# A change to a kernel

A Trainium2 kernel in raw Bass. Each change is traced through the code before it is run; then its result is given, and at the end why.

## The inputs

From the reference program:

~~~python
kernel_name = 'mk_cond_resid_d1_seqx_r2_7c2c72'
_drawn_inputs = setup_inputs
def setup_inputs(seed: int=0):
    np.random.seed(seed)
    _w = jnp.asarray
    def _rec_inputs():
        import jax
        import jax.numpy as jnp
        _rk = jax.random.key(seed)
        x = 7.22e-05 + 1 * jax.random.normal(jax.random.fold_in(_rk, 1), (32, 512, 512), jnp.float32)
        _lenS = 512 - jax.random.randint(jax.random.fold_in(_rk, 7), (32,), 0, max(1, 512 // 4) + 1, jnp.int32)
        _lenS2 = 512 - jax.random.randint(jax.random.fold_in(_rk, 8), (32,), 0, max(1, 512 // 4) + 1, jnp.int32)
        cond_512 = 0.0061147 + 1.02565 * jax.random.normal(jax.random.fold_in(_rk, 11), (32, 256), jnp.float32)
        return (x, cond_512)
    x, cond_512 = _rec_inputs()
    def _L0_cond_setup():
        import jax, jax.numpy as jnp
        import numpy as np
        import math
        HEAD_NUM = 16
        EPS = 1e-08
        def modulated_linear(x, s, aff_w, aff_b, w, b):
            style = s @ aff_w.T + aff_b
            w_mod = w[None, :, :] * style[:, None, :]
            demod = jax.lax.rsqrt(jnp.sum(w_mod * w_mod, axis=2) + EPS)
            w_mod = w_mod * demod[:, :, None]
            return jnp.einsum('bni,boi->bno', x, w_mod) + b
        key = jax.random.key(seed)
        ks = jax.random.split(key, 6)
        B, N, F, S = (8, 512, 512, 256)
        return {'x': jax.random.normal(ks[0], (B, N, F), dtype=jnp.float32), 's': jax.random.normal(ks[1], (B, S), dtype=jnp.float32), 'k_aff_w': jax.random.normal(ks[2], (F, S), dtype=jnp.float32) * 0.02, 'k_aff_b': jnp.ones((F,), dtype=jnp.float32), 'k_w': jax.random.normal(ks[3], (F, F), dtype=jnp.float32) * 0.02, 'k_b': jnp.zeros((F,), dtype=jnp.float32), 'o_aff_w': jax.random.normal(ks[4], (F, S), dtype=jnp.float32) * 0.02, 'o_aff_b': jnp.ones((F,), dtype=jnp.float32), 'o_w': jax.random.normal(ks[5], (F, F), dtype=jnp.float32) * 0.02, 'o_b': jnp.zeros((F,), dtype=jnp.float32)}
    _L0_cond_all = _L0_cond_setup()
    _L0_cond_in = {k: v for k, v in _L0_cond_all.items() if k in ('k_aff_w', 'k_aff_b', 'k_w', 'k_b', 'o_aff_w', 'o_aff_b', 'o_w', 'o_b')}
    del _L0_cond_all
    return {'x': x, 'cond_512': cond_512, 'L0_cond_k_aff_w': _L0_cond_in['k_aff_w'], 'L0_cond_k_aff_b': _L0_cond_in['k_aff_b'], 'L0_cond_k_w': _L0_cond_in['k_w'], 'L0_cond_k_b': _L0_cond_in['k_b'], 'L0_cond_o_aff_w': _L0_cond_in['o_aff_w'], 'L0_cond_o_aff_b': _L0_cond_in['o_aff_b'], 'L0_cond_o_w': _L0_cond_in['o_w'], 'L0_cond_o_b': _L0_cond_in['o_b']}
def setup_inputs(seed=0):
    import zlib
    import numpy as np
    out = dict(_drawn_inputs(seed))
    spreads = {'L0_cond_k_aff_b': (1.0, 0.2),
     'L0_cond_k_b': (0.0, 0.1),
     'L0_cond_o_aff_b': (1.0, 0.2),
     'L0_cond_o_b': (0.0, 0.1)}
    factors = {}
    for name, (base, spread) in spreads.items():
        noise = np.random.default_rng([zlib.crc32(name.encode()), seed]).standard_normal(out[name].shape)
        drawn = base * np.exp(spread * noise) if base else spread * noise
        out[name] = jnp.asarray(drawn.astype(out[name].dtype))
    for name, factor in factors.items():
        out[name] = (out[name] * factor).astype(out[name].dtype)
    return out
~~~

## The kernel

This version passes the check below.

~~~python
from contextlib import ExitStack
import concourse.bass as bass
from concourse import mybir
from concourse.alu_op_type import AluOpType as ALU
F32 = mybir.dt.float32
F32R = mybir.dt.float32r
ACT = mybir.ActivationFunctionType
AX_X = mybir.AxisListType.X
P = 128
B, N, F, S = 32, 512, 512, 256
H, D = 16, 32
C = F // P
HC = H // C
G = N // P
U = P // 8
Q = 4
SC = S // P
SLOTS = 4
SCALE = float(D) ** -0.5
EPS = 1e-8
DMA = 16
class Step:
    def __init__(self, lap, j, m=None):
        self.lap, self.j, self.m = lap, j, m
        self.t, self.k, self.sv, self.cd = (m is None or back <= m < B + back for back in range(4))
    def batch(self, back):
        return self.lap * SLOTS + (self.j - back)
    def times(self, per, back, more=0):
        return self.lap * (SLOTS * per) + (per * (self.j - back) + more)
    def first(self, steps):
        return self.m is not None and self.m < steps
def wait(eng, sem, value):
    if not isinstance(value, int) or value > 0:
        eng.wait_ge(sem, value)
def run_steps(eng, step, setup):
    for m in range(SLOTS):
        if m < len(setup):
            setup[m]()
        step(Step(m // SLOTS, m % SLOTS, m))
    with eng.Fori(1, B // SLOTS) as lap:
        for j in range(SLOTS):
            step(Step(lap, j))
    for m in range(B, B + 3):
        step(Step(m // SLOTS, m % SLOTS, m))
def build(nc, x, cond_t, k_aff_t, k_aff_b, k_w_t, k_b, o_aff_t, o_aff_b, o_w_t, o_b, ident_in, mask_in, out, demod_dram):
    x_v = x.rearrange("b (g p) i -> b p g i", p=P)
    out_v = out.rearrange("b (g p) o -> b g p o", p=P)
    with ExitStack() as ctx:
        def sb(name, shape, dtype=F32):
            return ctx.enter_context(nc.sbuf_tensor(name, shape, dtype))
        ident = sb("ident", [P, P])
        mask = sb("mask", [P, 32])
        wk = sb("wk", [P, 2, C, F], F32R)
        wo = sb("wo", [P, 2, C, F], F32R)
        o_bias = sb("o_bias", [P, F])
        k_bias = sb("k_bias", [P, C])
        factors = sb("factors", [P, B, 3 * C])
        cur = sb("cur", [P, SLOTS, 3 * C])
        demod_o = sb("demod_o", [P, F])
        xs = sb("xs", [P, SLOTS, G, F])
        xt = sb("xt", [P, 2, C, N], F32R)
        ks = sb("ks", [P, C, N])
        kt_in = sb("kt_in", [P, H, P])
        kt = sb("kt", [P, P, H])
        vs = sb("vs", [P, U, P])
        sm = sb("sm", [P, 2, 512])
        pr = sb("pr", [P, 2, 512])
        mx = sb("mx", [P, 2, U])
        den = sb("den", [P, 2, U])
        rden = sb("rden", [P, 2, U])
        pq = sb("pq", [P, 2, 512])
        pt = sb("pt", [P, G, U, P])
        ot = sb("ot", [P, H, P])
        oc = sb("oc", [P, C, N])
        os_ = sb("os_", [P, 2, C, N], F32R)
        yo = sb("yo", [P, 2, F])
        names = """style_in ident_in_sb wk_in rest_in wo_in demod_stored demod_row x_ready0 x_ready1 x_ready2 x_ready3 kt_landed
             oc_landed stored0 stored1 stored2 stored3
            style_k_ps var_k_ps style_o_ps var_o_ps wk_squared wo_squared wk_hi wo_hi wk_lo wo_lo
            root_k root_o link_k link_o zeroed
            xt_ps k_ps v_ps s_ps av_ps o_ps
            cur_style_k cur_demod_k cur_style_o kt_ready xt_hi xt_lo ks_ready vs_ready exp_ready ot_ready os_hi os_lo
            s_read max_ready shifted sum_ready inv_ready prob_ready turned pt_ready yo_ready
            x_bias_ready out_ready""".split()
        s = {name: ctx.enter_context(nc.semaphore(name)) for name in names}
        x_ready = [s[f"x_ready{j}"] for j in range(SLOTS)]
        stored = [s[f"stored{j}"] for j in range(SLOTS)]
        def bank_pair(name):
            return ctx.enter_context(nc.psum_tensor(name, [P, 2, 512], F32))
        ps_t = bank_pair("ps_t")
        ps_p = bank_pair("ps_p")
        ps_s = bank_pair("ps_s")
        ps_a = bank_pair("ps_a")
        stage_k = pt[:, :, :, :].rearrange("p g u f -> p (g u f)")
        wk_t = stage_k[:, 0:C * F].rearrange("p (c f) -> p c f", c=C)
        wk_sq = stage_k[:, C * F:2 * C * F].rearrange("p (c f) -> p c f", c=C)
        aff_k = stage_k[:, 2 * C * F:(2 * C + SC) * F].rearrange("p (k f) -> p k f", k=SC)
        wo_t = oc
        wo_sq = ot[:, :, :].rearrange("p h t -> p (h t)").rearrange("p (c f) -> p c f", c=C)
        aff_o = vs[:, :, :].rearrange("p u f -> p (u f)")[:, 0:SC * F].rearrange("p (k f) -> p k f", k=SC)
        var_o, tmp_o, inv_o = pr[0:B, 0, :], pr[0:B, 1, :], demod_o[0:B, :]
        small = yo[:, :, :].rearrange("p a f -> p (a f)")
        var_k, inv_k, tmp_k = (small[:, C * B * n:C * B * n + C * B] for n in range(3))
        style_sq = small[:, 3 * C * B:5 * C * B].rearrange("p (m c b) -> p m c b", m=2, c=C)
        cond = small[:, 5 * C * B:(5 * C + SC) * B].rearrange("p (c b) -> p c b", c=SC)
        aff_b = small[:, (5 * C + SC) * B:(5 * C + SC) * B + 2 * C].rearrange("p (m c) -> p m c", m=2)
        block = ctx.enter_context(nc.Block())
        @block.sync
        def _(sp):
            def early(value):
                if not isinstance(value, int):
                    sp.lower_val(value)
                return value
            def address(ap):
                early(ap.offset * 4)
                return ap
            def step(st):
                j = st.j
                if st.cd:
                    early(st.times(4, 3))
                    sp.wait_ge(s["ot_ready"], st.times(4, 3, 4))
                    wait(sp, s["os_hi"], st.times(4, 3))
                    wait(sp, s["os_lo"], st.times(4, 3))
                    for g in range(G):
                        for hh in range(HC):
                            sp.dma_start(oc[32 * hh:32 * hh + 32, :, P * g:P * g + P],
                                         ot[32 * g:32 * g + 32, hh:H:HC, :]).then_inc(s["oc_landed"], DMA)
                    row = address(demod_dram[st.batch(3), :].partition_broadcast(P))
                    wait(sp, s["yo_ready"], st.times(4, 3))
                    sp.dma_start(demod_o[:, :], row).then_inc(s["demod_row"], DMA)
                if st.t:
                    x_next = address(x_v[st.batch(0)])
                    if not st.first(SLOTS):
                        sp.wait_ge(stored[j], st.lap * (G * DMA))
                    sp.dma_start(xs[:, j, :, :], x_next).then_inc(x_ready[j], DMA)
                if st.k:
                    early(st.times(4, 1))
                    sp.wait_ge(s["ks_ready"], st.times(4, 1, 4))
                    wait(sp, s["kt_ready"], st.times(4, 1))
                    for hh in range(HC):
                        for g in range(G):
                            sp.dma_start(kt_in[32 * g:32 * g + 32, hh:H:HC, :],
                                         ks[32 * hh:32 * hh + 32, :, P * g:P * g + P]).then_inc(s["kt_landed"], DMA)
                if st.cd:
                    for g in range(G):
                        rows = address(out_v[st.batch(3), g])
                        sp.wait_ge(s["out_ready"], st.times(4, 3, g + 1))
                        sp.dma_start(rows, xs[:, (j - 3) % SLOTS, g, :]).then_inc(stored[(j - 3) % SLOTS], DMA)
            def load(pairs, sem):
                for src, dst in pairs:
                    sp.dma_start(dst, src).then_inc(s[sem], DMA)
            def setup_k():
                load(((cond_t.rearrange("(c p) b -> p c b", p=P), cond),
                      (k_aff_t.rearrange("(c p) i -> p c i", p=P), aff_k),
                      (k_aff_b, aff_b[:, 0, :])), "style_in")
                load(((k_w_t.rearrange("(c p) o -> p c o", p=P), wk_t),
                      (k_b, k_bias[:, :])), "wk_in")
                load(((ident_in, ident[:, :]),), "ident_in_sb")
            def setup_rest():
                load(((mask_in, mask[:, :]),
                      (o_b.partition_broadcast(P), o_bias[:, :])), "rest_in")
                load(((o_w_t.rearrange("(c p) o -> p c o", p=P), wo_t[:, :, :]),
                      (o_aff_t.rearrange("(c p) i -> p c i", p=P), aff_o),
                      (o_aff_b, aff_b[:, 1, :])), "wo_in")
            def store_demod():
                sp.wait_ge(s["link_o"], 7)
                sp.dma_start(demod_dram, inv_o).then_inc(s["demod_stored"], DMA)
                sp.wait_ge(s["demod_stored"], DMA)
            run_steps(sp, step, [setup_k, setup_rest, store_demod])
            for j in range(SLOTS):
                sp.wait_ge(stored[j], (B // SLOTS) * G * DMA)
        @block.tensor
        def _(pe):
            def attention_out(st, k):
                if k == 0:
                    pe.wait_ge(s["vs_ready"], st.times(4, 3, 4))
                    pe.wait_ge(s["pt_ready"], st.times(4, 3, 4))
                wait(pe, s["ot_ready"], st.times(4, 3, k - 1))
                for ul in range(4):
                    for g in range(G):
                        u = 4 * k + ul
                        last = nc.tensor.matmul(ps_a[32 * g:32 * g + 32, k % 2, P * ul:P * ul + P],
                                                vs[:, u, 32 * g:32 * g + 32], pt[:, g, u, :],
                                                start=True, stop=True)
                last.then_inc(s["av_ps"], 1)
            def v_rows(st, k):
                if k < 2 and (st.m is None or st.m <= B):
                    wait(pe, s["xt_lo"], st.times(4, 1, 3 + k))
                else:
                    wait(pe, s["vs_ready"], st.times(4, 2, k - 1))
                for ul in range(4):
                    u = 4 * k + ul
                    last = nc.tensor.transpose(ps_t[:, k % 2, P * ul:P * ul + P],
                                               kt[:, 8 * u:8 * u + 8, :].rearrange("p t h -> p (t h)"), ident[:, :])
                last.then_inc(s["v_ps"], 1)
            def scores_wait(st, g):
                if g == 0:
                    pe.wait_ge(s["kt_ready"], st.times(4, 2, 4))
                wait(pe, s["s_read"], st.times(4, 2, g - 1))
            def scores(st, g):
                for u in range(U):
                    for q in range(Q):
                        t = 8 * u + 2 * q
                        rows = kt[32 * g:32 * g + 32, t:t + 2, :].rearrange("p t h -> p (t h)")
                        last = nc.tensor.matmul(ps_s[32 * q:32 * q + 32, g % 2, 32 * u:32 * u + 32], rows, rows,
                                                start=True, stop=True)
                last.then_inc(s["s_ps"], 1)
            def x_transposes(st, c):
                if c == 0:
                    pe.wait_ge(x_ready[st.j], (st.lap + 1) * DMA)
                if c >= 2:
                    pe.wait_ge(s["xt_lo"], st.times(4, 0, c - 1))
                elif st.sv:
                    pe.wait_ge(s["vs_ready"], st.times(4, 2, 3 + c))
                else:
                    wait(pe, s["xt_lo"], st.times(4, 1, 3 + c))
                for g in range(G):
                    last = nc.tensor.transpose(ps_t[:, c % 2, P * g:P * g + P],
                                               xs[:, st.j, g, P * c:P * c + P], ident[:, :])
                last.then_inc(s["xt_ps"], 1)
            def product(bank, weight, w_cols, data, d_cols, weight_stationary, split_until=None):
                terms = [(a, b, i) for i in range(C) for a, b in ((0, 0), (0, 1), (1, 0))]
                for n, (a, b, i) in enumerate(terms):
                    w, d = weight[:, a, i, w_cols], data[:, b, i, d_cols]
                    if split_until and n % 3 == 0:
                        lo_ready, count = split_until
                        pe.wait_ge(lo_ready, count(i + 1))
                    stationary, moving = (w, d) if weight_stationary else (d, w)
                    last = nc.tensor.matmul(bank, stationary, moving, start=(n == 0), stop=(n == len(terms) - 1))
                return last
            def k_projection(st, c):
                if c >= 2:
                    pe.wait_ge(s["ks_ready"], st.times(4, 1, c - 1))
                elif st.first(4):
                    wait(pe, s["ks_ready"], st.times(4, 2, 3 + c))
                else:
                    pe.wait_ge(s["yo_ready"], st.times(4, 4, 3 + c))
                product(ps_p[:, c % 2, :], wk, slice(P * c, P * c + P), xt, slice(0, N), True,
                        (s["xt_lo"], lambda n: st.times(4, 1, n)) if c == 0 else None).then_inc(s["k_ps"], 1)
            def o_projection(st, g):
                if g < 2 and st.k:
                    pe.wait_ge(s["ks_ready"], st.times(4, 1, 3 + g))
                else:
                    wait(pe, s["yo_ready"], st.times(4, 3, g - 1))
                product(ps_p[:, g % 2, :], wo, slice(0, F), os_, slice(P * g, P * g + P), False,
                        (s["os_lo"], lambda n: st.times(4, 3, n)) if g == 0 else None).then_inc(s["o_ps"], 1)
            def step(st):
                if st.k:
                    k_projection(st, 0)
                if st.cd:
                    for k in range(4):
                        if st.sv and k == 3:
                            scores_wait(st, 0)
                        attention_out(st, k)
                elif st.sv:
                    scores_wait(st, 0)
                for g in range(4):
                    if st.sv:
                        scores(st, g)
                        if g < G - 1:
                            scores_wait(st, g + 1)
                        v_rows(st, g)
                    if st.k and g < C - 1:
                        k_projection(st, g + 1)
                for g in range(4):
                    if st.cd:
                        o_projection(st, g)
                    if st.t:
                        x_transposes(st, g)
            def styles(aff, bank, sem):
                for c in range(C):
                    for k in range(SC):
                        last = nc.tensor.matmul(bank[:, B * c:B * c + B], aff[:, k, P * c:P * c + P], cond[:, k, :],
                                                start=(k == 0), stop=(k == SC - 1))
                last.then_inc(s[sem], 1)
            def setup_k():
                pe.wait_ge(s["style_in"], 3 * DMA)
                styles(aff_k, ps_s[:, 0, :], "style_k_ps")
                pe.wait_ge(s["link_k"], 2)
                pe.wait_ge(s["wk_squared"], 1)
                for c in range(C):
                    for k in range(C):
                        last = nc.tensor.matmul(ps_s[:, 1, B * c:B * c + B], wk_sq[:, k, P * c:P * c + P],
                                                style_sq[:, 0, k, :], start=(k == 0), stop=(k == C - 1))
                last.then_inc(s["var_k_ps"], 1)
                pe.wait_ge(s["ident_in_sb"], DMA)
            def split_k():
                pe.wait_ge(s["wk_lo"], 1)
            def setup_o():
                pe.wait_ge(s["wo_in"], 3 * DMA)
                styles(aff_o, ps_a[:, 0, :], "style_o_ps")
                pe.wait_ge(s["link_o"], 2)
                pe.wait_ge(s["wo_squared"], 1)
                for k in range(C):
                    last = nc.tensor.matmul(ps_a[0:B, 1, :], style_sq[:, 1, k, :], wo_sq[:, k, :],
                                            start=(k == 0), stop=(k == C - 1))
                last.then_inc(s["var_o_ps"], 1)
                pe.wait_ge(s["wo_lo"], 1)
            run_steps(pe, step, [setup_k, split_k, setup_o])
        @block.scalar
        def _(act):
            def kt_rows(st, k):
                if k == 0:
                    act.wait_ge(s["kt_landed"], st.times(H * DMA, 2, H * DMA))
                    wait(act, s["s_ps"], st.times(4, 2))
                    wait(act, s["v_ps"], st.times(4, 2))
                nc.scalar.activation(kt[:, 32 * k:32 * k + 32, :],
                                     kt_in[:, :, 32 * k:32 * k + 32].rearrange("p h t -> p t h"),
                                     ACT.Copy).then_inc(s["kt_ready"], 1)
            def out_columns(st, k):
                if k == 0:
                    wait(act, s["oc_landed"], st.times(H * DMA, 3))
                act.wait_ge(s["av_ps"], st.times(4, 3, k + 1))
                nc.scalar.activation(ot[:, :, 32 * k:32 * k + 32],
                                     ps_a[:, k % 2, :].rearrange("p (t h) -> p h t", h=H),
                                     ACT.Copy).then_inc(s["ot_ready"], 1)
            def v_out(st, k):
                if k == 0:
                    wait(act, s["av_ps"], st.times(4, 2))
                act.wait_ge(s["v_ps"], st.times(4, 2, k + 1))
                nc.scalar.activation(vs[:, 4 * k:4 * k + 4, :], ps_t[:, k % 2, :].rearrange("p (u f) -> p u f", u=4),
                                     ACT.Copy).then_inc(s["vs_ready"], 1)
            def exps(st, g):
                act.wait_ge(s["shifted"], st.times(4, 2, g + 1))
                wait(act, s["turned"], st.times(4, 2, g - 1))
                nc.scalar.activation(pr[:, g % 2, :], sm[:, g % 2, :], ACT.Exp, scale=SCALE).then_inc(s["exp_ready"], 1)
            def spread(st, g):
                if g == 0:
                    wait(act, s["av_ps"], st.times(4, 2))
                act.wait_ge(s["turned"], st.times(4, 2, g + 1))
                for q in range(Q):
                    rows = slice(32 * q, 32 * q + 32)
                    last = nc.scalar.activation(pt[rows, g, :, 32 * q:32 * q + 32],
                                                pq[rows, g % 2, :].rearrange("p (u f) -> p u f", u=U), ACT.Copy)
                last.then_inc(s["pt_ready"], 1)
            def k_out(st, c):
                if c == 0:
                    act.wait_ge(s["cur_demod_k"], st.times(1, 1, 1))
                    wait(act, s["kt_landed"], st.times(H * DMA, 1))
                act.wait_ge(s["k_ps"], st.times(4, 1, c + 1))
                slot = (st.j - 1) % SLOTS
                nc.scalar.activation(ks[:, c, :], ps_p[:, c % 2, :], ACT.Identity, bias=k_bias[:, c:c + 1],
                                     scale=cur[:, slot, C + c:C + c + 1]).then_inc(s["ks_ready"], 1)
            def os_high(st, c):
                if c == 0:
                    act.wait_ge(s["cur_style_o"], st.times(1, 3, 1))
                    act.wait_ge(s["oc_landed"], st.times(H * DMA, 3, H * DMA))
                    wait(act, s["o_ps"], st.times(4, 3))
                slot = (st.j - 3) % SLOTS
                nc.scalar.activation(os_[:, 0, c, :], oc[:, c, :], ACT.Copy,
                                     scale=cur[:, slot, 2 * C + c:2 * C + c + 1]).then_inc(s["os_hi"], 1)
            def x_high(st, c):
                if c == 0:
                    act.wait_ge(s["cur_style_k"], st.times(1, 0, 1))
                    wait(act, s["k_ps"], st.times(4, 0))
                act.wait_ge(s["xt_ps"], st.times(4, 0, c + 1))
                nc.scalar.activation(xt[:, 0, c, :], ps_t[:, c % 2, :], ACT.Copy,
                                     scale=cur[:, st.j, c:c + 1]).then_inc(s["xt_hi"], 1)
            def current(st, back, sem):
                cols = {"cur_style_k": 0, "cur_demod_k": C, "cur_style_o": 2 * C}[sem]
                nc.scalar.activation(cur[:, (st.j - back) % SLOTS, cols:cols + C],
                                     factors[:, st.batch(back), cols:cols + C], ACT.Copy).then_inc(s[sem], 1)
            def step(st):
                if st.t:
                    current(st, 0, "cur_style_k")
                if st.k:
                    current(st, 1, "cur_demod_k")
                if st.cd:
                    current(st, 3, "cur_style_o")
                if st.sv:
                    kt_rows(st, 0)
                for k in range(4):
                    if st.sv and k < 3:
                        kt_rows(st, k + 1)
                for k in range(4):
                    if st.cd:
                        out_columns(st, k)
                if st.k:
                    k_out(st, 0)
                for g in range(4):
                    if st.sv:
                        v_out(st, g)
                        exps(st, g)
                    if st.cd and g == 2:
                        for c in range(C):
                            os_high(st, c)
                    if st.k and g < C - 1:
                        k_out(st, g + 1)
                    if st.sv and 0 < g < 3:
                        spread(st, g - 1)
                if st.t:
                    x_high(st, 0)
                    if not st.cd:
                        x_high(st, 1)
                if st.sv:
                    spread(st, 2)
                if st.t:
                    if st.cd:
                        x_high(st, 1)
                    x_high(st, 2)
                if st.sv:
                    spread(st, 3)
                if st.t:
                    x_high(st, 3)
            def setup_k():
                act.wait_ge(s["wk_in"], 2 * DMA)
                nc.scalar.activation(wk_sq, wk_t, ACT.Square).then_inc(s["wk_squared"], 1)
                nc.scalar.activation(wk[:, 0, :, :], wk_t, ACT.Copy).then_inc(s["wk_hi"], 1)
                act.wait_ge(s["link_k"], 3)
                nc.scalar.activation(tmp_k, var_k, ACT.Sqrt).then_inc(s["root_k"], 1)
            def demod_k_ready():
                act.wait_ge(s["link_k"], 8)
            def setup_o():
                act.wait_ge(s["wo_in"], 3 * DMA)
                nc.scalar.activation(wo_sq, wo_t[:, :, :], ACT.Square).then_inc(s["wo_squared"], 1)
                nc.scalar.activation(wo[:, 0, :, :], wo_t[:, :, :], ACT.Copy).then_inc(s["wo_hi"], 1)
                act.wait_ge(s["link_o"], 3)
                nc.scalar.activation(tmp_o, var_o, ACT.Sqrt).then_inc(s["root_o"], 1)
                act.wait_ge(s["zeroed"], 1)
            run_steps(act, step, [setup_k, demod_k_ready, setup_o])
        @block.vector
        def _(dve):
            def scores_in(st, g):
                r = g % 2
                blocks = sm[:, r, :].rearrange("p (u f) -> p u f", u=U)
                dve.wait_ge(s["s_ps"], st.times(4, 2, g + 1))
                wait(dve, s["exp_ready"], st.times(4, 2, g - 1))
                nc.vector.tensor_tensor(blocks, ps_s[:, r, :].rearrange("p (u f) -> p u f", u=U),
                                        mask[:, :].unsqueeze(1).to_broadcast([P, U, 32]), ALU.add).then_inc(s["s_read"], 1)
                dve.wait_ge(s["s_read"], st.times(4, 2, g + 1))
                nc.vector.tensor_reduce(mx[:, r, :], blocks, AX_X, ALU.max).then_inc(s["max_ready"], 1)
            def probabilities(st, g):
                r = g % 2
                blocks = pr[:, r, :].rearrange("p (u f) -> p u f", u=U)
                dve.wait_ge(s["exp_ready"], st.times(4, 2, g + 1))
                nc.vector.tensor_reduce(den[:, r, :], blocks, AX_X, ALU.add).then_inc(s["sum_ready"], 1)
                dve.wait_ge(s["sum_ready"], st.times(4, 2, g + 1))
                nc.vector.reciprocal(rden[:, r, :], den[:, r, :]).then_inc(s["inv_ready"], 1)
                dve.wait_ge(s["inv_ready"], st.times(4, 2, g + 1))
                nc.vector.tensor_tensor(blocks, blocks, rden[:, r, :].unsqueeze(2).to_broadcast([P, U, 32]),
                                        ALU.mult).then_inc(s["prob_ready"], 1)
                dve.wait_ge(s["prob_ready"], st.times(4, 2, g + 1))
                wait(dve, s["pt_ready"], st.times(4, 2, g - 1))
                nc.vector.transpose(pq[:, r, :], pr[:, r, :]).then_inc(s["turned"], 1)
            def os_low(st, c):
                slot = (st.j - 3) % SLOTS
                dve.wait_ge(s["os_hi"], st.times(4, 3, c + 1))
                nc.vector.scalar_tensor_tensor(
                    out=os_[:, 1, c, :], in0=oc[:, c, :], scalar=cur[:, slot, 2 * C + c:2 * C + c + 1],
                    in1=os_[:, 0, c, :].bitcast(F32), op0=ALU.mult, op1=ALU.subtract).then_inc(s["os_lo"], 1)
            def demodulated(st, g):
                if g == 0:
                    dve.wait_ge(s["demod_row"], st.times(DMA, 3, DMA))
                wait(dve, s["out_ready"], st.times(4, 3, g - 1))
                dve.wait_ge(s["o_ps"], st.times(4, 3, g + 1))
                nc.vector.tensor_tensor(yo[:, g % 2, :], ps_p[:, g % 2, :], demod_o[:, :], ALU.mult).then_inc(s["yo_ready"], 1)
            def x_low(st, c):
                dve.wait_ge(s["xt_hi"], st.times(4, 0, c + 1))
                nc.vector.scalar_tensor_tensor(out=xt[:, 1, c, :], in0=ps_t[:, c % 2, :], scalar=cur[:, st.j, c:c + 1],
                                               in1=xt[:, 0, c, :].bitcast(F32), op0=ALU.mult,
                                               op1=ALU.subtract).then_inc(s["xt_lo"], 1)
            def step(st):
                if st.sv:
                    scores_in(st, 0)
                    scores_in(st, 1)
                    probabilities(st, 0)
                    scores_in(st, 2)
                    probabilities(st, 1)
                if st.cd:
                    for c in range(C):
                        os_low(st, c)
                if st.sv:
                    scores_in(st, 3)
                if st.t and not st.cd:
                    x_low(st, 0)
                if st.sv:
                    probabilities(st, 2)
                if st.cd:
                    demodulated(st, 0)
                    if st.t:
                        x_low(st, 0)
                    demodulated(st, 1)
                elif st.t:
                    x_low(st, 1)
                if st.sv:
                    probabilities(st, 3)
                if st.t and st.cd:
                    x_low(st, 1)
                if st.cd:
                    demodulated(st, 2)
                if st.t:
                    x_low(st, 2)
                    x_low(st, 3)
                if st.cd:
                    demodulated(st, 3)
            def style(m, bank, sem):
                dst = factors[:, :, 2 * m * C:(2 * m + 1) * C].rearrange("p b c -> p c b")
                nc.vector.tensor_tensor(dst, bank[:, 0:C * B].rearrange("p (c b) -> p c b", c=C),
                                        aff_b[:, m, :].unsqueeze(2).to_broadcast([P, C, B]), ALU.add).then_inc(s[sem], 1)
                dve.wait_ge(s[sem], 1)
                nc.vector.tensor_tensor(style_sq[:, m, :, :], dst, dst, ALU.mult).then_inc(s[sem], 1)
            def inverse_root(var, inv, tmp, sem, root):
                dve.wait_ge(s[root], 1)
                nc.vector.reciprocal(inv, tmp).then_inc(s[sem], 1)
                dve.wait_ge(s[sem], 4)
                nc.vector.tensor_tensor(tmp, inv, inv, ALU.mult).then_inc(s[sem], 1)
                dve.wait_ge(s[sem], 5)
                nc.vector.scalar_tensor_tensor(out=tmp, in0=tmp, scalar=-0.5, in1=var,
                                               op0=ALU.mult, op1=ALU.mult).then_inc(s[sem], 1)
                dve.wait_ge(s[sem], 6)
                nc.vector.scalar_tensor_tensor(out=inv, in0=tmp, scalar=1.5, in1=inv,
                                               op0=ALU.add, op1=ALU.mult).then_inc(s[sem], 1)
            def setup_k():
                dve.wait_ge(s["style_k_ps"], 1)
                style(0, ps_s[:, 0, :], "link_k")
                dve.wait_ge(s["wk_hi"], 1)
                nc.vector.tensor_tensor(wk[:, 1, :, :], wk_t, wk[:, 0, :, :].bitcast(F32),
                                        ALU.subtract).then_inc(s["wk_lo"], 1)
                dve.wait_ge(s["var_k_ps"], 1)
                nc.vector.tensor_scalar(var_k, ps_s[:, 1, 0:C * B], EPS, None, ALU.add).then_inc(s["link_k"], 1)
                inverse_root(var_k, inv_k, tmp_k, "link_k", "root_k")
                dve.wait_ge(s["link_k"], 7)
                nc.vector.tensor_copy(factors[:, :, C:2 * C].rearrange("p b c -> p c b"),
                                      inv_k.rearrange("p (c b) -> p c b", c=C)).then_inc(s["link_k"], 1)
            def setup_o():
                dve.wait_ge(s["style_o_ps"], 1)
                style(1, ps_a[:, 0, :], "link_o")
                dve.wait_ge(s["wo_hi"], 1)
                nc.vector.tensor_tensor(wo[:, 1, :, :], wo_t[:, :, :], wo[:, 0, :, :].bitcast(F32),
                                        ALU.subtract).then_inc(s["wo_lo"], 1)
                dve.wait_ge(s["var_o_ps"], 1)
                nc.vector.tensor_scalar(var_o, ps_a[0:B, 1, :], EPS, None, ALU.add).then_inc(s["link_o"], 1)
                inverse_root(var_o, inv_o, tmp_o, "link_o", "root_o")
                dve.wait_ge(s["rest_in"], 2 * DMA)
            run_steps(dve, step, [setup_k, lambda: None, setup_o])
        @block.gpsimd
        def _(pool):
            def shift(st, g):
                r = g % 2
                blocks = sm[:, r, :].rearrange("p (u f) -> p u f", u=U)
                pool.wait_ge(s["max_ready"], st.times(4, 2, g + 1))
                nc.gpsimd.tensor_tensor(blocks, blocks, mx[:, r, :].unsqueeze(2).to_broadcast([P, U, 32]),
                                        ALU.subtract).then_inc(s["shifted"], 1)
            def step(st):
                if st.sv:
                    for g in range(G):
                        shift(st, g)
                if st.cd:
                    for g in range(G):
                        if g == 0:
                            pool.wait_ge(s["x_bias_ready"], st.times(1, 3, 1))
                        pool.wait_ge(s["yo_ready"], st.times(4, 3, g + 1))
                        rows = xs[:, (st.j - 3) % SLOTS, g, :]
                        nc.gpsimd.tensor_tensor(rows, rows, yo[:, g % 2, :], ALU.add).then_inc(s["out_ready"], 1)
                if st.t:
                    pool.wait_ge(s["xt_ps"], st.times(4, 0, 4))
                    rows = xs[:, st.j, :, :]
                    nc.gpsimd.tensor_tensor(rows, rows, o_bias[:, :].unsqueeze(1).to_broadcast([P, G, F]),
                                            ALU.add).then_inc(s["x_bias_ready"], 1)
            def setup_bias():
                pool.wait_ge(s["rest_in"], 2 * DMA)
            def setup_zeros():
                pool.wait_ge(s["wk_lo"], 1)
                pool.wait_ge(s["var_k_ps"], 1)
                nc.gpsimd.memset(pt[:, :, :, :], 0.0).then_inc(s["zeroed"], 1)
            run_steps(pool, step, [setup_bias, setup_zeros])
def kernel(x, cond_512, L0_cond_k_aff_w, L0_cond_k_aff_b, L0_cond_k_w, L0_cond_k_b,
           L0_cond_o_aff_w, L0_cond_o_aff_b, L0_cond_o_w, L0_cond_o_b):
    import numpy as np
    import concourse.bacc as bacc
    from concourse.bass_utils import run_bass_kernel_spmd
    def columns(v):
        return np.ascontiguousarray(np.asarray(v).reshape(C, P).T)
    token = np.arange(P)[:, None] % 32 // H
    arrays = {
        "x": np.ascontiguousarray(x),
        "cond_t": np.ascontiguousarray(np.asarray(cond_512).T),
        "k_aff_t": np.ascontiguousarray(np.asarray(L0_cond_k_aff_w).T),
        "k_aff_b": columns(L0_cond_k_aff_b),
        "k_w_t": np.ascontiguousarray(np.asarray(L0_cond_k_w).T),
        "k_b": columns(L0_cond_k_b),
        "o_aff_t": np.ascontiguousarray(np.asarray(L0_cond_o_aff_w).T),
        "o_aff_b": columns(L0_cond_o_aff_b),
        "o_w_t": np.ascontiguousarray(np.asarray(L0_cond_o_w).T),
        "o_b": np.ascontiguousarray(L0_cond_o_b),
        "ident": np.eye(P, dtype=np.float32),
        "mask": np.where(token == np.arange(32)[None, :] // H, 0.0, -1e30).astype(np.float32),
    }
    nc = bacc.Bacc("TRN2", target_bir_lowering=False, num_devices=1)
    args = [nc.dram_tensor(f"in_{name}", a.shape, F32, kind="ExternalInput").ap() for name, a in arrays.items()]
    out = nc.dram_tensor("out", (B, N, F), F32, kind="ExternalOutput").ap()
    demod_dram = nc.dram_tensor("demod_dram", (B, F), F32, kind="Internal").ap()
    build(nc, *args, out, demod_dram)
    got = run_bass_kernel_spmd(nc, [{f"in_{k}": a for k, a in arrays.items()}], core_ids=[0])
    return got.results[0]["out"]
~~~

## The check

Each version is built for the chip and then run in the instruction-level simulator with its race detector on. The run must end, and the outputs must be finite and agree with the reference within bounds. A version can fail by a data race, a semaphore race, a deadlock, NaN or inf, wrong values, a read of memory that it has not written, or a refusal by the build. The simulator fills memory that was never written with NaN and refuses most reads of bytes that still belong to an earlier tile.

## Change 1, to the kernel above

~~~diff
--- before.py
+++ after.py
@@ -367,12 +367,13 @@
                     current(st, 1, "cur_demod_k")
                 if st.cd:
                     current(st, 3, "cur_style_o")
-                if st.sv:
-                    kt_rows(st, 0)
+                if st.k and st.sv:
+                    for k in range(4):
+                        kt_rows(st, k)
                 for k in range(4):
-                    if st.sv and k < 3:
-                        kt_rows(st, k + 1)
-                for k in range(4):
+                    if st.sv and not st.k and k == 3:
+                        for n in range(4):
+                            kt_rows(st, n)
                     if st.cd:
                         out_columns(st, k)
                 if st.k:
@@ -380,6 +381,8 @@
                 for g in range(4):
                     if st.sv:
                         v_out(st, g)
+                        if st.t and not st.cd and g == 3:
+                            x_high(st, 0)
                         exps(st, g)
                     if st.cd and g == 2:
                         for c in range(C):
@@ -389,7 +392,8 @@
                     if st.sv and 0 < g < 3:
                         spread(st, g - 1)
                 if st.t:
-                    x_high(st, 0)
+                    if st.cd or not st.sv:
+                        x_high(st, 0)
                     if not st.cd:
                         x_high(st, 1)
                 if st.sv:
~~~

### Trace

1. The diff edits only `step` on the scalar queue.
 - Hunk 1a: `if st.sv: kt_rows(st, 0)` plus the loop giving rows 1 to 3 becomes four calls under `if st.k and st.sv`. Touches `kt`, `kt_in`, `kt_ready` and the waits on `kt_landed`, `s_ps`, `v_ps`.
 - Hunk 1b: with `st.sv and not st.k`, the four calls stand inside the out_columns loop at `k == 3`. Neighbours: `ot`, `ps_a`, `av_ps`, `ot_ready`.
 - Hunk 2: `x_high(st, 0)` is added after `v_out(st, 3)` and before `exps(st, 3)` when `st.t and not st.cd` within `st.sv`. Touches `xt`, `ps_t` bank 0, `cur`, `xt_hi`.
 - Hunk 3: the old `x_high(st, 0)` is guarded by `st.cd or not st.sv`.

2. Flags by step: t holds for m = 0..31, k for 1..32, sv for 2..33, cd for 3..34. For the hardware loop `m is None` makes all four true. So m=2 is t,k,sv; m=3..31 all; m=32 k,sv,cd; m=33 sv,cd; m=34 cd.

3. Hunk 1a, number of calls. m=2, the loop laps and m=32 have k and sv, so rows 0,1,2,3 are issued first, which is the old order exactly. Inside the loop `not st.k` is False, so nothing is issued twice. m=0, 1, 34 issue none, as before. Only m=33 has sv without k, and there the inner loop gives rows 0..3 once. `kt_ready` totals stay 4 per sv step, 128 at the end.

4. Hunk 1b at m=33 (lap 8, j=1). Scalar order: out_columns 0, 1, 2, then kt_rows 0..3, then out_columns 3. Could the tensor queue wait for kt before producing what out_columns 2 needs? Its code: `if st.sv and k == 3: scores_wait(st, 0)`, then `attention_out(st, 3)`. times(4,2) = 128 + 4·(1−2) = 124; times(4,3) = 128 − 8 = 120. attention_out 0, 1, 2 come before scores_wait; they need `vs_ready` and `pt_ready` at 124 (from m=32) and `ot_ready` at 119, 120, 121.
 out_columns 0 raises ot_ready to 121 on av_ps 121, so attention_out 2 runs and av_ps reaches 123. out_columns 2 passes with ot_ready 123. kt_rows then raises kt_ready to 128, scores_wait asks 128, and attention_out 3 (ot_ready 122) raises av_ps to 124, so out_columns 3 passes. No cycle here.

5. The waits of the moved kt_rows at m=33. Row 0 asks `kt_landed` ≥ times(256, 2, 256) = 32·256 = 8192, `s_ps` ≥ 124 and `v_ps` ≥ 124. The landing DMAs are issued by the sync queue at m=32 under `st.k`, after ks_ready 128 and kt_ready 124. kt_ready after m=32 is 4·31 = 124, from calls that still run early at m=32. s_ps and v_ps at 124 are the previous step's last matmul and transpose increments. None of these depends on out_columns 3 of m=33, and with the s_ps and v_ps waits the row writes to kt come after every earlier reader.

6. Did an out_columns call depend on kt_rows running earlier? At m=33 out_columns 0 waits `oc_landed` ≥ times(256, 3) = 7680, meaning the DMAs that read the old `ot` have landed, and `av_ps` for its own bank. Both are direct. Bank reuse in ps_a is guarded by ot_ready in attention_out, one bank per parity. The sync queue's cd part waits ot_ready 124, reached after out_columns 3. Nothing on that path needed kt_ready earlier; the suspicion of a lost implied order does not hold.

7. Hunks 2 and 3, number of calls. m=0 and m=1: not sv, so the late x_high 0 runs. m=2: t, sv, not cd, so the early call runs at g=3 and the late one is skipped. m=3..31 and the loop: cd, late call only. x_high increments stay one per column in order 0..3, so `xt_hi` values keep meaning.

8. m=2 (lap 0, j=2): can x_high 0 stall exps 3 into a cycle? It waits cur_style_k 3, `k_ps` ≥ 8 and `xt_ps` ≥ 9. The tensor queue must finish scores 3, v_rows 3, k_projection 3 and x_transposes 0.
 - scores 3 needs s_read 2, given by scores_in 1 at the start of the vector step.
 - v_rows 3 needs vs_ready 2, from v_out 1.
 - k_projection 1, 2, 3 need ks_ready 4, 5, 6; k_out 0 and k_out 1 precede v_out 2 on the scalar queue and give 5 and 6.
 - x_transposes 0 needs x_ready2 at 16 and vs_ready 3, from v_out 2.
 None of these needs exps 3. So x_high 0 is met; before it v_out 3 only needed v_ps 4.

9. The vector queue at m=2: scores_in 0, 1, probabilities 0, scores_in 2, probabilities 1, scores_in 3, `x_low(st, 0)`, probabilities 2. scores_in 3 needs s_ps 4 and exp_ready 2; x_low 0 needs xt_hi 9, now from the early call. exps 3 needs shifted 4 (Pool, after max_ready 4 from scores_in 3, ahead of x_low 0) and turned 2 (probabilities 1). probabilities 2 needs exp_ready 3, and its transpose pt_ready 1 from spread 0, issued at g=1. Then x_high 1 (xt_ps 10, from x_transposes 1 after vs_ready 4) frees x_low 1, spread 2 follows turned 3, and x_transposes 2 and 3 follow xt_lo 9 and 10. The chain closes.

10. Races of the early x_high 0. It writes `xt[:, 0, 0, :]`, whose readers are this step's k_projections, covered by `wait(act, s["k_ps"], st.times(4, 0))` = 8, and the previous x_low, finished before those projections by the xt_lo wait in projection 0. It reads ps_t bank 0, written by x_transposes 0, covered by xt_ps 9; the Trainium skill warns that two engines on one PSUM bank and quadrant at once raise a collision. x_transposes 1 writes bank 1, x_transposes 2 re-enters bank 0 only at xt_lo 9, and x_low 0 reads it only at xt_hi 9. v_out 3 read bank 1. No overlap.

11. Did a reader use xt_hi as proof that exps 3 was done? pr row 1 is read by probabilities 3 after its own exp_ready 4; sm row 1 is rewritten at m=3 by scores_in 1 after exp_ready 4. exps 3's write to pr row 1 follows turned 2. Each has its own wait, so the swap removes no cover.

12. Weighing: no operand, shape, space or arithmetic changes, and every call occurs once. The riskiest access is the early x_high 0 write into xt at m=2, closed by `wait(act, s["k_ps"], st.times(4, 0))`; the delayed kt_rows at m=33 is fed by attention_out 0..2 ahead of scores_wait. Expected: the run ends with the same values.

Verdict before the run: it passes the check (chance of passing: 95 in 100).

### Result

The version passed the check.

## Why change 1 passed

A near version deadlocked:

~~~text
DeadlockException: Deadlock detected!
simulate(): machine quiescent with 10 timeline(s) still parked — deadlock:
  Core 0: PE waits for ACT, ACT waits for PE.
  The program has branches, so an instruction said to be still to come may never run.
  Core 0: PE is stuck at I-4107 (EventSemaphore, just before kernel.py:182): kt_ready (Sem141) is 124 and must be >= 128. ACT I-5394 (Activation, kernel.py:307) would add 1, but comes 2 instructions after I-5390, where ACT is stuck; 3 more instructions would add to it.
[cut]
~~~

From that version to this one:

~~~diff
--- before.py
+++ after.py
@@ -371,10 +371,10 @@
                     for k in range(4):
                         kt_rows(st, k)
-                if st.cd:
-                    for k in range(4):
+                for k in range(4):
+                    if st.sv and not st.k and k == 3:
+                        for n in range(4):
+                            kt_rows(st, n)
+                    if st.cd:
                         out_columns(st, k)
-                if st.sv and not st.k:
-                    for k in range(4):
-                        kt_rows(st, k)
                 if st.k:
                     k_out(st, 0)
~~~

The tightest place is step m=33, the only one with `st.sv` and not `st.k`. There the tensor queue runs attention_out 0, 1 and 2, then `scores_wait(st, 0)`, which asks kt_ready for 124 + 4 = 128, and only then `attention_out(st, 3)`, which produces the last av_ps increment. The scalar queue must therefore issue all four kt_rows before it waits for that increment in out_columns 3. The line `if st.sv and not st.k and k == 3:` puts them exactly there: after out_columns 2, which needs only av_ps 123, and before out_columns 3, which needs 124.

The near version ran all four out_columns first and the kt_rows after them. Its message shows the tensor queue stuck with kt_ready at 124 and needing 128, while the scalar queue is stuck two instructions before the activation that would add the first of the four missing increments. That fits out_columns 3 waiting for av_ps 124 ahead of the four kt_rows; the message does not print the scalar queue's own semaphore, so that half is likely. The rule, that a queue stuck at a wait issues nothing behind it, comes from the code's order and the message.

On a chip. No chip run of this version is shown, and a pass in the simulator leaves that open.

The trace in hindsight. The forecast was right. Step 4 decided it, by placing scores_wait between attention_out 2 and attention_out 3 and showing kt_ready reach 128 before out_columns 3 asks for av_ps 124. Recounted, its numbers hold: kt_ready 124 to 128, ot_ready 121 to 123, av_ps 123 then 124. Steps 8 to 10 closed the moved x_high 0 at m=2, and the pass agrees.

To carry over. When calls are moved across waits on one queue, check the peeled steps where some flags are off: each increment the other queue needs before its next product must be issued ahead of the wait for that product.
